# A change to a kernel

A Trainium2 kernel in raw Bass. Each change is traced through the code before it is run; then its result is given, and at the end why.

## The inputs

From the reference program:

~~~python
kernel_name = 'mk_seq_preln_d2_jaxref_r8_0fda52'
~~~

The reference program's inputs, by name, type and shape:

~~~text
L0_attn_x: float32 [2, 1024, 128]
L0_attn_norm_attn_w: float32 [128]
L0_attn_Wq: float32 [128, 128]
L0_attn_Wk: float32 [128, 32]
L0_attn_Wv: float32 [128, 32]
L0_attn_Wo: float32 [128, 128]
L0_attn_qn_w: float32 [8]
L0_attn_kn_w: float32 [8]
L0_attn_ssm_norm_w: float32 [128]
L0_attn_Wx: float32 [128, 320]
L0_attn_Wdt: float32 [64, 128]
L0_attn_bdt: float32 [128]
L0_attn_A_log: float32 [128, 128]
L0_attn_Dp: float32 [128]
L0_attn_Wsel: float32 [128, 128]
L0_attn_bsel: float32 [128]
L0_attn_sel_gate: float32 [128]
L0_attn_Wimp: float32 [128, 128]
L0_attn_bimp: float32 [128]
L0_attn_Wg: float32 [128, 128]
L0_attn_bg: float32 [128]
L0_attn_Wout: float32 [128, 128]
L0_attn_norm_ffn_w: float32 [128]
L0_attn_W1: float32 [128, 1024]
L0_attn_W2: float32 [512, 128]
L0_ffn_scores: float32 [512, 8]
L0_ffn_expert_weights: float32 [512, 2]
L0_ffn_expert_indices: int32 [512, 2]
L0_ffn_w1: float32 [8, 128, 512]
L0_ffn_w2: float32 [8, 512, 128]
L0_ffn_bias: float32 [128]
L1_attn_W_dq: float32 [32, 128]
L1_attn_W_uq: float32 [128, 32]
L1_attn_W_dkv: float32 [32, 128]
L1_attn_W_uk: float32 [128, 32]
L1_attn_W_uv: float32 [128, 32]
L1_attn_W_o: float32 [128, 128]
L1_ffn_w_r1: float32 [128, 32]
L1_ffn_b_r1: float32 [32]
L1_ffn_w_r2: float32 [32, 8]
L1_ffn_b_r2: float32 [8]
L1_ffn_w_h1: float32 [128, 32]
L1_ffn_b_h1: float32 [32]
L1_ffn_w_h2: float32 [32, 1]
L1_ffn_b_h2: float32 [1]
L1_ffn_expert_w1: float32 [8, 256, 64]
L1_ffn_expert_b1: float32 [8, 64]
L1_ffn_expert_w2: float32 [8, 64, 384]
L1_ffn_expert_b2: float32 [8, 384]
L1_ffn_w_s1: float32 [256, 64]
L1_ffn_b_s1: float32 [64]
L1_ffn_w_s2: float32 [64, 384]
L1_ffn_b_s2: float32 [384]
L1_ffn_shared_weight: float32 []
L1_ffn_w_f1: float32 [128, 256]
L1_ffn_b_f1: float32 [256]
L1_ffn_w_f2: float32 [256, 128]
L1_ffn_b_f2: float32 [128]
L1_ffn_integration_weight: float32 [128]
L1_ffn_mu: float32 [128]
~~~

## The kernel

This version passes the check below. Parts that the changes do not touch are left out, as marked.

~~~python
import numpy as np
import concourse.bass as bass
from concourse import mybir
from contextlib import ExitStack, contextmanager
F32 = mybir.dt.float32
BF16 = mybir.dt.bfloat16
I32 = mybir.dt.int32
ALU = mybir.AluOpType
ACT = mybir.ActivationFunctionType
AX = mybir.AxisListType
D = 128
BATCH, SEQ = 2, 1024
# ... lines 13 to 222 left out
def attention(k, tag, q_lin, k_lin, k_heads, v_aug, causal, attn_t):
# ... lines 224 to 228 left out
    MROW = 96
    KROWS = MROW + 3
    QT = SEQ // TILE
    with ExitStack() as ctx:
        qa = [k.sb(f"{tag}_qa{i}", [KROWS, 4, SEQ], BF16, ctx) for i in range(2)]
        ka = [k.sb(f"{tag}_ka{i}", [KROWS, nk, SEQ], BF16, ctx) for i in range(2)]
# ... lines 235 to 264 left out
        half_end = [max(s for s, u in enumerate(exp_units) if u[0] == qb) for qb in range(2)]
        MID = half_end[0] + 1
        DUE = MID - 6 if not causal else MID - 5
        cost = [n + 70 for _, _, _, n in max_units]
        own_from = min(n for n in range(NM + 1) if sum(cost[n:]) * NE <= sum(cost) * (DUE + 1))
        stream = [(0, n) for n in range(own_from, NM)] + [(1, n) for n in range(own_from)]
        places, done, spent = [], 0, 0
        for place in range(2 * NE):
            upto = done
            while upto < NM and spent + cost[stream[upto][1]] / 2 <= sum(cost) * (place + 1) / (2 * NE):
                spent += cost[stream[upto][1]]
                upto += 1
            places.append(stream[done:upto])
            done = upto
        assert done == NM
        first_half = sum(1 for u in max_units if u[0] < QT // 2)
        assert own_from >= first_half
        def slot_of(unit):
            return next(p for p in range(2 * NE) if unit in places[p]) // 2
        done_half = [slot_of((1, first_half - 1)), slot_of((0, NM - 1))]
        loaded = k.sem(f"{tag}_loaded")
        const_ready = k.sem(f"{tag}_const")
        q_cleared = [k.sem(f"{tag}_q_cleared{i}") for i in range(2)]
        k_cleared = [k.sem(f"{tag}_k_cleared{i}") for i in range(2)]
        max_scored = k.sem(f"{tag}_max_scored")
        max_taken = k.sem(f"{tag}_max_taken")
        mparts_ready = [k.sem(f"{tag}_mparts_ready{h}") for h in range(2)]
        mturned = [k.sem(f"{tag}_mturned{h}") for h in range(2)]
        mrow_ready = [k.sem(f"{tag}_mrow_ready{h}") for h in range(2)]
        mrow_sent = [k.sem(f"{tag}_mrow_sent{h}") for h in range(2)]
        exp_scored = k.sem(f"{tag}_exp_scored")
        probs_ready = k.sem(f"{tag}_probs_ready")
        pv_done = k.sem(f"{tag}_pv_done")
        osb_ready = k.sem(f"{tag}_osb_ready")
        oturned = k.sem(f"{tag}_oturned")
        normed = k.sem(f"{tag}_normed")
        own_dve = k.sem(f"{tag}_own_dve")
        own_norm = k.sem(f"{tag}_own_norm")
        final_turned = k.sem(f"{tag}_final_turned")
        final_copied = k.sem(f"{tag}_final_copied")
        vst = [k.sb(f"{tag}_vst{i}", [128, QT, nk, 32], F32, ctx) for i in range(2)]
        vstaged = k.sem(f"{tag}_vstaged")
        with nc.Block() as block:
            @block.sync
            def _(sp):
                def load(i, g, b):
                    toks = slice(b * SEQ, (b + 1) * SEQ)
                    ks = bass.ds(g, 1) if shared else bass.ds(4 * g, 4)
                    for j in range(9):
                        rows = slice(HD * j, HD * j + HD)
                        sp.dma_start(qa[b][rows, :, :], q_lin[Q_ORDER[j], :, bass.ds(4 * g, 4), toks])\
                            .then_inc(loaded, 16)
                        sp.dma_start(ka[b][rows, :, :], k_lin[K_ORDER[j], :, ks, toks]).then_inc(loaded, 16)
                def rows(i, b, half):
                    sp.wait_ge(mrow_ready[half], i + 1)
                    for p in range(3):
                        sp.dma_start(qa[b][MROW + p:MROW + p + 1, :, sl(half)],
                                     mrow[4 * p:4 * p + 4, half, :]).then_inc(mrow_sent[half], 16)
                def body(g, b, last, first=False):
                    i = 2 * g + b
                    if not last:
                        if first:
                            sp.wait_ge(q_cleared[1], 1)
                            sp.wait_ge(k_cleared[1], 2)
                        else:
                            sp.wait_ge(exp_scored, NE * i)
                        load(i + 1, g if b == 0 else g + 1, 1 - b)
                    rows(i, b, 1)
                    if not last:
                        rows(i + 1, 1 - b, 0)
                sp.wait_ge(q_cleared[0], 1)
                sp.wait_ge(k_cleared[0], 2)
                load(0, 0, 0)
                rows(0, 0, 0)
                body(0, 0, False, True)
                body(0, 1, False)
                with sp.Fori(1, GROUPS - 1) as g:
                    body(g, 0, False)
                    body(g, 1, False)
                body(GROUPS - 1, 0, False)
# ... lines 345 to 358 stand in the diff
                    return 0 if shared else j
                def max_unit(i, b, n):
                    qt, j, half, w = max_units[n]
                    if n == 0:
                        pe.wait_ge(loaded, 18 * 16 * (i + 1))
                    pe.wait_ge(max_taken, NM * i + max(n - 1, 0))
                    diag = causal and half * BLK + w == (qt + 1) * TILE
                    out = scores_max[n % 2]
                    ins = nc.tensor.matmul(out[:, 0:w], qa[b][0:ROWS, j, sl(qt, TILE)],
                                           ka[b][0:ROWS, kj(j), half * BLK:half * BLK + w], start=True, stop=not diag)
                    if diag:
                        ins = nc.tensor.matmul(out[:, w - TILE:w], ident_b[:, :], mask_qk[:, :], start=False, stop=True)
                    ins.then_inc(max_scored, 1)
                def turn_max(i, half):
                    pe.wait_ge(mparts_ready[half], i + 1)
                    if not (isinstance(i, int) and i == 0):
                        pe.wait_ge(normed, 2 * i - 1 + half)
                    for t in range(4):
                        last = nc.tensor.matmul(turned[0:12, sl(t, TILE)],
                                                mparts[:, 4 * half + t, :, :].rearrange("p a j -> p (a j)"),
                                                ident_b[:, :], start=True, stop=True)
                    last.then_inc(mturned[half], 1)
                def exp_unit(i, b, s):
                    qb, kt, hp, c0 = exp_units[s]
                    if s == 0:
                        pe.wait_ge(mrow_sent[0], 48 * (i + 1))
                    if s == MID:
                        pe.wait_ge(mrow_sent[1], 48 * (i + 1))
                    pe.wait_ge(probs_ready, NE * i + max(s - 1, 0))
                    for jj in range(2):
                        j = 2 * hp + jj
                        out = scores_exp[2 * (s % 2) + jj]
                        diag = causal and kt // 4 == qb
                        ins = nc.tensor.matmul(out[:, c0:BLK], ka[b][:, kj(j), sl(kt, TILE)],
                                               qa[b][:, j, qb * BLK + c0:(qb + 1) * BLK], start=True, stop=not diag)
                        if diag:
                            ins = nc.tensor.matmul(out[:, c0:c0 + TILE], ident_b[:, :], mask_kq[:, :],
                                                   start=False, stop=True)
                    ins.then_inc(exp_scored, 1)
                def pv_quad(i, kt_slot, vstage, part):
                    qb, kt, _, c0 = exp_units[kt_slot]
                    if part == 0:
                        pe.wait_ge(probs_ready, NE * i + kt_slot + 2)
                        if kt_slot == 0:
                            pe.wait_ge(vstaged, i + 1)
                        if kt_slot == 0 or kt_slot == MID:
                            pe.wait_ge(osb_ready, 2 * i + qb)
                    mid = (c0 + BLK) // 2
                    cols = slice(c0, mid) if part == 0 else slice(mid, BLK)
                    for j in range(4):
                        last = nc.tensor.matmul(out_acc[32 * j:32 * j + 32, cols], vstage[:, kt, kj(j), :],
                                                probs[(kt_slot + j // 2) % 4][:, j % 2, cols],
                                                start=kt == 0 and part == 0,
                                                stop=kt_slot + 1 == half_end[qb], skip_group_check=True)
                    if part == 1:
                        last.then_inc(pv_done, 2)
                def turn_out(i, qb):
                    pe.wait_ge(osb_ready, 2 * i + qb + 1)
                    pe.wait_ge(normed, 2 * i + qb)
                    if qb == 0:
                        pe.wait_ge(mrow_ready[1], i + 1)
                    elif not (isinstance(i, int) and i == 2 * GROUPS - 1):
                        pe.wait_ge(mrow_ready[0], i + 2)
                    for t in range(4):
                        last = nc.tensor.matmul(turned[:, sl(t, TILE)], osb[:, sl(t, TILE)], k.m("ident"),
                                                start=True, stop=True)
                    last.then_inc(oturned, 1)
                def first_pass(i, b, place, last):
                    for ahead, n in places[place]:
                        if ahead == 0:
                            max_unit(i, b, n)
                        elif not last:
                            max_unit(i + 1, 1 - b, n)
                def body(g, b, last, first=False):
                    i = 2 * g + b
                    for s in range(NE):
                        odd = s % 2 == 1
                        if odd and s > 1:
                            products_with_v = (i, s - 3, vst[b])
                        elif odd and not first:
# ... lines 439 to 456 left out
                pe.wait_ge(const_ready, 3)
# ... lines 458 to 503 left out
                            out_copy(i, 0)
                        if s == 3 and not last:
                            stage_next(g, b)
                        if s == done_half[1] + 2:
                            rows(i, 1)
                        if s == done_half[0] + 2 and not last:
                            rows(i + 1, 0)
                def stage_next(g, b):
                    i = 2 * g + b
                    act.wait_ge(pv_done, NE * i)
                    g1 = g if b == 0 else g + 1
                    vs = bass.ds(g1, 1) if shared else bass.ds(4 * g1, 4)
                    nb_ = 1 - b
                    nc.scalar.copy(vst[nb_][:, :, :, :], v_aug[:, nb_ * QT:(nb_ + 1) * QT, vs, :]).then_inc(vstaged, 1)
                nc.scalar.activation(k.warm[:, :], k.m("ident")[0:1, 0:1], ACT.Exp)
                vs = slice(0, 1) if shared else slice(0, 4)
                nc.scalar.copy(vst[0][:, :, :, :], v_aug[:, 0:QT, vs, :]).then_inc(vstaged, 1)
                rows(0, 0)
                body(0, 0, False, True)
                body(0, 1, False)
                with act.Fori(1, GROUPS - 1) as g:
                    body(g, 0, False)
                    body(g, 1, False)
                body(GROUPS - 1, 0, False)
                body(GROUPS - 1, 1, True)
                out_copy(2 * GROUPS - 1, 1)
                for n in range(NBLK):
                    act.wait_ge(final_turned, n + 1)
                    nc.scalar.copy(attn_t[:, sl(n)], scores_max[n % 2][:, :]).then_inc(final_copied, 1)
            @block.vector
            def _(dve):
                def link(ins, value, sem=own_dve):
                    ins.then_inc(sem, 1)
                    dve.wait_ge(sem, value)
                def take_max(i, n):
                    qt, j, half, w = max_units[n]
                    dve.wait_ge(max_scored, NM * i + n + 1)
                    nc.vector.reduce_max(mx[:, 4 * qt + j, half:half + 1], scores_max[n % 2][:, 0:w], AX.X)\
                        .then_inc(max_taken, 1)
                def combine(i, half):
                    base = 10 * i + 5 * half + 1
                    qts = slice(4 * half, 4 * half + 4)
                    mn, mr, mp = mneg[:, qts, :], mres[:, qts, :], mparts[:, qts, :, :]
                    dve.wait_ge(max_taken, NM * i + (first_half if half == 0 else NM))
                    if not (isinstance(i, int) and i == 0):
                        dve.wait_ge(mturned[half], i)
                    link(nc.vector.tensor_reduce(mn, mx[:, 16 * half:16 * half + 16, :]
                                                 .rearrange("p (q j) h -> p q j h", q=4), AX.X, ALU.max), base + 1)
                    link(nc.vector.tensor_scalar_mul(mn, mn, -1.0), base + 2)
                    link(nc.vector.tensor_copy(mp[:, :, 0, :], mn), base + 3)
                    link(nc.vector.tensor_tensor(mr, mn, mp[:, :, 0, :], ALU.subtract), base + 4)
                    link(nc.vector.tensor_copy(mp[:, :, 1, :], mr), base + 5)
                    nc.vector.tensor_tensor(mp[:, :, 2, :], mr, mp[:, :, 1, :], ALU.subtract)\
                        .then_inc(mparts_ready[half], 1)
                    dve.wait_ge(mparts_ready[half], i + 1)
                def out_norm(i, g, b, qb):
                    dve.wait_ge(oturned, 2 * i + qb + 1)
                    dve.wait_ge(normed, 2 * i + qb)
                    tv = turned[:, :].rearrange("p (t j c) -> p t j c", t=4, j=4)
                    link(nc.vector.reciprocal(rden[:, :, :], tv[:, :, :, 8]), 2 * i + qb + 1, own_norm)
                    t0 = b * QT + 4 * qb
                    dst = attn_tok[:, t0:t0 + 4, bass.ds(32 * g, 32)].rearrange("p t (j c) -> p t j c", j=4)
                    nc.vector.tensor_tensor(dst, tv[:, :, :, 0:8],
                                            rden[:, :, :].unsqueeze(3).to_broadcast([128, 4, 4, 8]), ALU.mult)\
                        .then_inc(normed, 1)
                def body(g, b, last, first=False):
                    i = 2 * g + b
                    for s in range(NE):
                        for ahead, n in places[2 * s] + places[2 * s + 1]:
                            if ahead == 0:
                                take_max(i, n)
                            elif not last:
                                take_max(i + 1, n)
                            if (ahead, n) == (0, NM - 1):
                                combine(i, 1)
                            if (ahead, n) == (1, first_half - 1) and not last:
                                combine(i + 1, 0)
                        if s == 3 and not first:
                            out_norm(i - 1, g if b == 1 else g - 1, 1 - b, 1)
                        if s == MID + 3:
# ... lines 584 to 589 stand in the diff
                    if n == first_half - 1:
                        combine(0, 0)
                body(0, 0, False, True)
                body(0, 1, False)
                with dve.Fori(1, GROUPS - 1) as g:
                    body(g, 0, False)
                    body(g, 1, False)
                body(GROUPS - 1, 0, False)
                body(GROUPS - 1, 1, True)
                out_norm(2 * GROUPS - 1, GROUPS - 1, 1, 1)
def products(k, tag, steps):
    nc = k.nc
    made = k.sem(f"{tag}_made")
    taken = {e: k.sem(f"{tag}_taken_{e}") for e in ("act", "dve")}
    def before(n, engine):
        return sum(1 for s in steps[:n] if s[0] == engine)
    def takers(eng, name):
        for n, (engine, _, take) in enumerate(steps):
            if engine == name:
                eng.wait_ge(made, n + 1)
                take(k.bank[n % 8]).then_inc(taken[name], 1)
    with nc.Block() as block:
        @block.tensor
        def _(pe):
            for n, (_, mms, _) in enumerate(steps):
                if n >= 8:
                    engine = steps[n - 8][0]
                    pe.wait_ge(taken[engine], before(n - 7, engine))
                for rows, cols, lhs, rhs, first, last in mms:
                    ins = nc.tensor.matmul(k.bank[n % 8][rows, cols], lhs, rhs, start=first, stop=last)
                ins.then_inc(made, 1)
        @block.scalar
        def _(act):
            takers(act, "act")
        @block.vector
        def _(dve):
            takers(dve, "dve")
def one(lhs, rhs, rows=slice(0, 128), cols=slice(0, BLK)):
    return [(rows, cols, lhs, rhs, True, True)]
def project_qkv(k, xa, qf, kf, v_aug):
    nc = k.nc
    cleared = k.sem("v_cleared")
    with nc.Block() as block:
        @block.gpsimd
        def _(pool):
            nc.gpsimd.memset(v_aug[:, :, :, :], 0.0).then_inc(cleared, 1)
            pool.wait_ge(cleared, 1)
            nc.gpsimd.memset(v_aug[:, :, :, HD:HD + 1], 1.0).then_inc(cleared, 1)
    steps = []
    for b in blocks(T):
        steps.append(("act", one(k.m("Wq"), xa[:, sl(b)]), lambda p, b=b: nc.scalar.copy(qf[:, sl(b)], p)))
    steps.append(("dve", [(slice(32 * b, 32 * b + 32), slice(0, BLK), k.m("Wk"), xa[:, sl(b)], True, True)
                          for b in blocks(T)], lambda p: nc.vector.tensor_copy(kf[:, :], p)))
    steps.append(("dve", [(slice(0, 128), sl(t, 32), xa[:, sl(t, TILE)], k.m("Wv"), True, True) for t in range(NT)],
                  lambda p: nc.vector.tensor_copy(v_aug[:, :, :, 0:HD],
                                                  p.rearrange("p (t g d) -> p t g d", t=NT, g=KV))))
    products(k, "qkv", steps)
def rope(k, tag, src, table, ncols, period, t1):
    nc = k.nc
    rotated = k.sem(f"{tag}_rotated")
    cos_done = k.sem(f"{tag}_cos_done")
    sin_done = k.sem(f"{tag}_sin_done")
    nb = ncols // BLK
    with nc.Block() as block:
        @block.tensor
        def _(pe):
            for b in range(nb):
                nc.tensor.matmul(k.bank[b][:, :], k.m("rot"), src[:, sl(b)], start=True, stop=True).then_inc(rotated, 1)
        @block.gpsimd
        def _(pool):
            for b in range(nb):
                nc.gpsimd.tensor_tensor(t1[:, sl(b)], src[:, sl(b)], table[:, 0, sl(b % (period // BLK))], ALU.mult)\
                    .then_inc(cos_done, 1)
        @block.vector
        def _(dve):
            for b in range(nb):
                dve.wait_ge(rotated, b + 1)
                dve.wait_ge(cos_done, b + 1)
                nc.vector.tensor_tensor(src[:, sl(b)], table[:, 1, sl(b % (period // BLK))], k.bank[b][:, :], ALU.mult)\
                    .then_inc(sin_done, 1)
# ... lines 670 to 1884 left out
~~~

## The check

Each version is built for the chip and then run in the instruction-level simulator with its race detector on. The run must end, and the outputs must be finite and agree with the reference within bounds. A version can fail by a data race, a semaphore race, a deadlock, NaN or inf, wrong values, a read of memory that it has not written, or a refusal by the build. The simulator fills memory that was never written with NaN and refuses most reads of bytes that still belong to an earlier tile. The race detector takes semaphore waits and drains, with what follows from them, as order. Queue order serves between TensorE's matmuls and transposes, except in the row-tile case below; on another engine it does not order a compute instruction's write after an earlier compute instruction's read, whatever the distance. It also counts as data races, when nothing orders them, two engines on one PSUM bank and 32-partition quadrant, reads included; two matmuls from different row tiles of one tiling mode into one bank and quadrant; and two Pool instructions in which different Q7 cores both read or both write the same 16 partitions, the cores being counted from each operand's start partition. A wait on an engine's compute instruction covers its earlier compute instructions. Most reads of SBUF or PSUM bytes last written under another tensor's name are refused, padding included.

## Change 1, to the kernel above

~~~diff
--- before.py
+++ after.py
@@ -345,14 +345,11 @@
                 body(GROUPS - 1, 1, True)
             @block.gpsimd
             def _(pool):
-                for b in range(2):
-                    nc.gpsimd.memset(ka[b][64:96, :, :], 0.0).then_inc(k_cleared[b], 1)
-                    pool.wait_ge(k_cleared[b], 1)
-                    nc.gpsimd.memset(ka[b][MROW:KROWS, :, :], 1.0).then_inc(k_cleared[b], 1)
-                    pool.wait_ge(k_cleared[b], 2)
+                nc.gpsimd.memset(ka[0][64:96, :, :], 0.0).then_inc(k_cleared[0], 1)
                 nc.gpsimd.tensor_copy(ident_b[:, :], k.m("ident")).then_inc(const_ready, 1)
                 nc.gpsimd.tensor_copy(mask_kq[:, :], k.m("mask_kq")).then_inc(const_ready, 1)
                 nc.gpsimd.tensor_copy(mask_qk[:, :], k.m("mask_qk")).then_inc(const_ready, 1)
+                nc.gpsimd.memset(ka[1][64:96, :, :], 0.0).then_inc(k_cleared[1], 1)
             @block.tensor
             def _(pe):
                 def kj(j):
@@ -584,6 +581,7 @@
                             out_norm(i, g, b, 0)
                 for b in range(2):
                     nc.vector.memset(qa[b][64:KROWS, :, :], 0.0).then_inc(q_cleared[b], 1)
+                    nc.vector.memset(ka[b][MROW:KROWS, :, :], 1.0).then_inc(k_cleared[b], 1)
                 link(nc.vector.memset(mx[:, :, :], -BIG), 1)
                 for n in range(own_from):
                     take_max(0, n)
~~~

### Trace

1. Hunks.
- Hunk 1 (GpSimd): the loop over `b` goes, and with it both ones-memsets of `ka[b][MROW:KROWS]` and the waits `pool.wait_ge(k_cleared[b], 1)` and `pool.wait_ge(k_cleared[b], 2)`. The stream becomes: memset `ka[0][64:96]` (+1 `k_cleared[0]`), three copies into `ident_b`, `mask_kq`, `mask_qk` (+1 `const_ready` each), memset `ka[1][64:96]` (+1 `k_cleared[1]`).
- Hunk 2 (VectorE): after each `qa[b][64:KROWS]` memset comes a memset of `ka[b][96:99]` to 1.0 (+1 `k_cleared[b]`).

2. Semaphore totals. Before, `k_cleared[b]` got 2 from GpSimd. After, it gets 1 from GpSimd and 1 from VectorE, total 2. The removed waits include the only printed wait for value 1. The remaining printed waits are `sp.wait_ge(k_cleared[0], 2)` and, in `body(0, 0, False, True)`, `sp.wait_ge(k_cleared[1], 2)`. Can different increments meet them? Value 2 needs both increments, so only one set satisfies each wait. `const_ready` still totals 3 against `pe.wait_ge(const_ready, 3)`. Lines 439 to 456 and 458 to 503 are left out.

3. Deadlock. The five GpSimd instructions have no waits. The VectorE memsets stand ahead of `link(nc.vector.memset(mx...), 1)` with no wait before them. `own_dve` is untouched: `base = 10 * i + 5 * half + 1` still follows the initial 1. Every increment SP needs arrives unconditionally.

4. Do the two engines' writes to `ka[b]` overlap? GpSimd writes partitions 64..95, VectorE writes 96..98. They are disjoint, in SBUF, so no bank rule applies. The Trainium skill, "SBUF — State Buffer", describes the shared DVE/GpSimd port as a lock that blocks the later instruction, which affects timing only.

5. Memsets against the loads. `load` writes `ka[b][rows]` with `rows = slice(HD * j, HD * j + HD)`, j = 0..8. `HD` is defined in omitted lines; `tv[:, :, :, 0:8]` and `tv[:, :, :, 8]` match 8. Trips: j=0 rows 0..7, j=4 rows 32..39, j=8 rows 64..71. The last overlaps GpSimd's 64..95. For b=0, `sp.wait_ge(k_cleared[0], 2)` precedes `load(0, 0, 0)`. For b=1, `sp.wait_ge(k_cleared[1], 2)` precedes `load(1, 0, 1)`. Each wait includes the GpSimd increment, so the DMA overwrites after the zeros land.

6. Who reads `ka[b][96:99]` first? `exp_unit` uses `ka[b][:, kj(j), sl(kt, TILE)]`, all 99 partitions. For i=0: VectorE memset, `k_cleared[0]` = 2, SP issues the loads, `loaded` = 18·16 = 288 at `max_unit` n=0, then `mrow_sent[0]` ≥ 48 at s=0, whose DMAs SP issues after the same wait. For i=1: `k_cleared[1]` = 2, loads, `loaded` ≥ 576, `mrow_sent[0]` ≥ 96. Later i, up to 2·GROUPS−1, reuse rows that nothing rewrites. Values are unchanged: ones in 96..98, zeros in 72..95, written under the name `ka[b]`.

7. VectorE neighbours. Order: `qa[0]`, `ka[0]`, `qa[1]`, `ka[1]`, `mx`. All are writes to different tensors, with no reads. Operand legality: BF16 SBUF output, start partition 96, three partitions, a quadrant start. Memset has no tensor inputs, so the two-input hang rule of the Trainium skill, "VectorE: DVE Perf Modes", has no first instruction to apply to.

8. GpSimd neighbours, now without waits. The check counts two Pool instructions in which different Q7 cores both read or both write the same 16 partitions, cores counted from each operand's start partition. The Trainium skill, "GPSIMD Engine Reference", states that consecutive Pool instructions are no barrier between cores. Counted this way:
- memset `ka[0][64:96]`: core 0 writes 64..79, core 1 writes 80..95.
- copy into `ident_b[:, :]`, the stationary operand against a 128-wide mask, starting at partition 0: core 4 writes 64..79, core 5 writes 80..95.
Are they ordered? Before, `pool.wait_ge(k_cleared[1], 2)` stood between the last memset and this copy, and covered all earlier Pool instructions. After, nothing stands there. Cores 0 and 4 both write partitions 64..79, unordered. The bytes belong to different tensors, but the rule as given speaks of partitions, and a same-partition both-read case shows that it is not about data dependence.

9. Remaining pairs. The copy into `mask_qk[:, :]` is followed directly by memset `ka[1][64:96]`: core 4 then core 0 on 64..79, again no wait. The two memsets use the same cores on the same partitions. The three copies all start at partition 0 and agree among themselves.

10. Weighing. Counts, values, deadlock and cross-engine order close through `sp.wait_ge(k_cleared[b], 2)`. The open fault is step 8, which exists on every schedule because no wait orders the first two Pool instructions; step 9 repeats it. The doubt is whether the rule also demands overlapping bytes, in which case the version would pass. By the rule's wording, the forecast is a data race between the `ka[0][64:96]` memset and the `ident_b` copy.

Verdict before the run: it fails with a data race (chance of passing: 33 in 100).

### Result

The version failed with a data race.

~~~text
RaceCondition: Serialization hazard (Pool instruction with Q7 core 0 writing SBUF partitions 64-79 then Pool instruction with Q7 core 4 writing SBUF partitions 64-79): the earlier instruction is Pool instruction #13 and engine Pool is only synchronized with Pool instructions through #12 when the current instruction issues; two Q7 cores both reading, or both writing, the same 16 SBUF partitions at the same time can corrupt data and hang the Pool engine (seen on trn2 hardware). Make the Pool engine wait for the earlier instruction's completion before it issues the current one.
Earlier instruction:
I-911 :  PL Memset out=[dt.bfloat16@attn0_ka0_set+65536:[[1024, 32], [1, 1024]]] mode=Const constant=0  update:S[attn0_k_cleared0]++1
Current instruction:
I-912 :  PL TensorCopy out=[dt.bfloat16@attn0_identb_set:[[128, 128], [1, 128]]] in=[dt.float32@mats_set:[[6282, 128], [1, 128]]]  update:S[attn0_const]++1
~~~

## Trying a fix

Step 8 found it: #13 (I-911) is the `ka[0]` memset, core 0; I-912 is the `ident_b` copy, core 4, both writing partitions 64-79. Step 9's second crossing needs a wait too. `k_cleared[0]` must be awaited at 2, since VectorE's increment could supply 1.

~~~diff
--- before.py
+++ after.py
@@ -347,7 +347,9 @@
             def _(pool):
                 nc.gpsimd.memset(ka[0][64:96, :, :], 0.0).then_inc(k_cleared[0], 1)
+                pool.wait_ge(k_cleared[0], 2)
                 nc.gpsimd.tensor_copy(ident_b[:, :], k.m("ident")).then_inc(const_ready, 1)
                 nc.gpsimd.tensor_copy(mask_kq[:, :], k.m("mask_kq")).then_inc(const_ready, 1)
                 nc.gpsimd.tensor_copy(mask_qk[:, :], k.m("mask_qk")).then_inc(const_ready, 1)
+                pool.wait_ge(const_ready, 3)
                 nc.gpsimd.memset(ka[1][64:96, :, :], 0.0).then_inc(k_cleared[1], 1)
             @block.tensor
~~~

Count 2 includes GpSimd's own increment, so the memset is complete before the first copy; count 3 covers all three copies before the `ka[1]` memset. VectorE's `ka[0]` memset has no wait ahead of it and the copies need nothing from elsewhere, so no cycle forms. The ones-memsets stay on VectorE. What remains is a fault in left-out lines, such as another `const_ready` increment or a later Pool instruction; both look unlikely. Chance of passing: 93 in 100.

The patched version passed the check.

The run confirms that the patched version passes the check, though it was not run on a chip. The patch cures the fault by completion waits and keeps the ones-memsets on VectorE. It gives up the GpSimd stream without waits: the first copy now also waits for VectorE's `qa[0]` and `ka[0]` memsets, because `k_cleared[0]` is shared. No run tested the `const_ready` hunk alone. The forecast's word on other `const_ready` increments is a guess at left-out lines.

## Why change 1 failed

The deciding rule comes from the check and the message: different Q7 cores must not both write the same 16 partitions unordered, cores counted from each operand's start partition. Shared bytes are not needed. Before the change, `pool.wait_ge(k_cleared[b], 2)` stood between the memsets and the copies. The message says that such overlap can corrupt data and hang the Pool engine, as seen on trn2 hardware. This kernel was not run on a chip.

The trace in hindsight. The deciding step was 8, and it holds: it named the pair that the message reports. The doubt in step 10, whether the rule also demands overlapping bytes, is settled: the two instructions write different tensors and are still refused. The second pair, in step 9, was not reported; the patched version orders it with `pool.wait_ge(const_ready, 3)`. Step 5 inferred `HD` = 8, step 6 leaned on loop code that is not all printed, and step 8 inferred the start and height of `ident_b`; I-912 prints 128 partitions.

To carry over. When waits are removed from a GpSimd stream, list for each unordered pair of Pool instructions which core touches which 16 partitions, counting from each operand's start partition. Two reads, or two writes, whose operands have different start partitions over shared partitions need a completion wait or an explicit drain between them, even when they belong to different tensors.
